# A change to a kernel

A Trainium2 kernel in raw Bass. Each change is traced through the code before it is run; then its result is given, and at the end why.

## The inputs

From the reference program:

~~~python
kernel_name = 'mk_macaron_d4_jaxref_r8_2a4abe'
~~~

The reference program's inputs, by name, type and shape:

~~~text
L0_attn_w: float32 [16, 256, 128]
L0_attn_Wq: float32 [128, 128]
L0_attn_Wk: float32 [128, 128]
L0_attn_Wv: float32 [128, 128]
L0_attn_Wr: float32 [128, 128]
L0_attn_u_bias: float32 [16, 8]
L0_attn_v_bias: float32 [16, 8]
L0_ffn_bn_gamma: float32 [128]
L0_ffn_bn_beta: float32 [128]
L0_ffn_w_q: float32 [2048, 128]
L0_ffn_keys_p: float32 [8, 32, 2, 128]
L0_ffn_down: float32 [8192, 128]
L0_ffn_up: float32 [8192, 128]
L1_attn_W_qkv: float32 [384, 128]
L1_attn_W_o: float32 [128, 128]
L1_ffn_wqkv: float32 [2, 128, 1536]
L1_ffn_q_scale: float32 [2, 64]
L1_ffn_k_scale: float32 [2, 64]
L1_ffn_wo: float32 [2, 512, 128]
L1_ffn_ln_g: float32 [2, 128]
L1_ffn_ln_b: float32 [2, 128]
L1_ffn_w1: float32 [2, 128, 682]
L1_ffn_b1: float32 [2, 682]
L1_ffn_w2: float32 [2, 341, 128]
L1_ffn_b2: float32 [2, 128]
L2_attn_W_q: float32 [128, 128]
L2_attn_W_k: float32 [128, 128]
L2_attn_W_v: float32 [128, 128]
L2_attn_b_q: float32 [128]
L2_attn_b_k: float32 [128]
L2_attn_b_v: float32 [128]
L2_ffn_router_w: float32 [128, 64]
L2_ffn_gate_w: float32 [64, 128, 64]
L2_ffn_up_w: float32 [64, 128, 64]
L2_ffn_down_w: float32 [64, 64, 128]
L2_ffn_shared_gate_w: float32 [128, 64]
L2_ffn_shared_up_w: float32 [128, 64]
L2_ffn_shared_down_w: float32 [64, 128]
L3_attn_latent_queries: float32 [1, 64, 16, 8]
L3_attn_W_k: float32 [128, 128]
L3_attn_W_v: float32 [128, 128]
L3_attn_W_g: float32 [1024, 128]
L3_attn_W_p: float32 [128, 128]
L3_ffn_w_gate: int32 [384, 128]
L3_ffn_w_up: int32 [384, 128]
L3_ffn_w_down: int32 [128, 384]
~~~

## The kernel

This version passes the check below. Parts that the changes do not touch are left out, as marked.

~~~python
from contextlib import ExitStack
import numpy as np
import concourse.bass as bass
from concourse import mybir
F32 = mybir.dt.float32
I32 = mybir.dt.int32
U32 = mybir.dt.uint32
ALU = mybir.AluOpType
ACT = mybir.ActivationFunctionType
AX = mybir.AxisListType.X
ds = bass.ds
P = 128
D = 128
NB = 16
L = 256
# ... lines 16 to 55 left out
    turn = np.zeros((D, 2, L))
# ... lines 57 to 79 left out
    half = np.arange(0, 64, 2, dtype=f)
    inv = (1.0 / 10000.0 ** (half / f(64))).astype(f).astype(np.float64)
    base = ((half + 0.4 * 64) / (1.4 * 64)).astype(np.float64)
# ... lines 83 to 105 left out
    return eng.dma_start(dst, src, allow_slow_non_contiguous=True).then_inc(sem, 16)
# ... lines 107 to 110 left out
        turned = ph.ps("turned", [P, NBLK, BLK])
        loaded = [ph.sem(f"loaded{q}") for q in range(4)]
        turned_up = ph.sem("turned_up")
        rows = x.rearrange("b (u p) c -> p (b u) c", p=P)
# ... lines 115 to 139 left out
        rows = ph.sb("rows", [P, NT, D])
        turned = ph.ps("turned", [P, NBLK, BLK])
# ... lines 142 to 175 left out
        at = [slice(s * BLK, (s + 1) * BLK) for s in range(NBLK)]
# ... lines 177 to 180 left out
        src = hs if learned else X
# ... lines 182 to 242 left out
    scale = D ** -0.5
# ... lines 244 to 247 left out
        S, E = ph.sb("S", [P, 2, L]), ph.sb("E", [P, 2, L])
        ET = ph.sb("ET", [P, 2, 2, P])
        least, total, share = (ph.sb(n, [P, 2]) for n in ("least", "total", "share"))
# ... lines 251 to 254 left out
        SC, TU = ph.ps("SC", [P, 2, 512]), ph.ps("TU", [P, 2, 512])
# ... lines 256 to 258 left out
        sm = {n: ph.sem(n) for n in names}
# ... lines 260 to 320 left out
                    dve.tensor_copy(xs[:, :], XN[:, seq]).then_inc(sm["staged"], 1)
# ... lines 322 to 349 left out
def head_attention(nc, tag, kind, R, XN, A, W, ident):
    nh, width, strip, ostrip, scale = HEADS[kind], WIDTH[kind], STRIP, OUT_STRIP[kind], SCALE[kind]
# ... lines 352 to 356 left out
    keys = (lambda t: L) if kind == "rel" else (lambda t: P * (t + 1))
# ... lines 358 to 361 left out
    with Phase(nc, tag) as ph:
# ... lines 363 to 365 left out
        S, E = ph.sb("S", [P, RS, L]), ph.sb("E", [P, RE, L])
        ET = ph.sb("ET", [P, RT, 2, P])
        least, total, share = (ph.sb(n, [P, 2 * NU]) for n in ("least", "total", "share"))
        oT = ph.sb("oT", [P, GO, L])
        PJ = ph.ps("PJ", [P, 2, 512])
        SC = ph.ps("SC", [P, NSC, 512])
        TU = ph.ps("TU", [P, NTU, 512])
        OT = ph.ps("OT", [P, 2, 512])
        wq, wk, wv = (ph.sb(n, [P, VW]) for n in ("wq", "wk", "wv"))
        wo = ph.sb("wo", [P, GO, D])
# ... lines 376 to 380 left out
            qk, rest1, rest2 = (ph.sb(n, [P, 2, L]) for n in ("qk", "rest1", "rest2"))
            part = ph.sb("part", [P, 3, 2, L], BF)
# ... lines 383 to 385 left out
        if kind == "rel":
            qv = ph.sb("qv", [P, 2, L])
            TP = ph.ps("TP", [P, 512])
            ub, vb = ph.sb("ub", [P, 1]), ph.sb("vb", [P, 1])
            wr = ph.sb("wr", [P, nh, 2, P])
            turn = ph.sb("turn", [P, 2, L])
# ... lines 392 to 409 left out
        sm = {n: ph.sem(n) for n in names}
# ... lines 411 to 429 left out
        with nc.Block() as block:
# ... lines 431 to 490 left out
                def stage(q):
                    if not isinstance(q, int) or q > 0:
                        pool.wait_ge(sm["v_made"], q)
                        pool.sem_inc(sm["passed"], 1)
                    pool.tensor_copy(xs[:, :], XN[:, ds(q * L, L)]).then_inc(sm["staged"], 1)
# ... lines 496 to 501 left out
                def split(q):
                    n = 5 * q
                    pool.wait_ge(sm["qk_ready"], q + 1)
                    if not isinstance(q, int) or q > 0:
                        pool.wait_ge(sm["spread_made"], G * q)
                    pool.sem_inc(sm["passed"], 1)
                    pool.tensor_copy(part[:, 0, :, :], qk[:, :, :]).then_inc(sm["split"], 1)
                    pool.wait_ge(sm["split"], n + 1)
                    pool.tensor_tensor(rest1[:, :, :], qk[:, :, :], part[:, 0, :, :], ALU.subtract).then_inc(sm["split"], 1)
                    pool.wait_ge(sm["split"], n + 2)
                    pool.sem_inc(sm["passed"], 1)
                    pool.tensor_copy(part[:, 1, :, :], rest1[:, :, :]).then_inc(sm["split"], 1)
                    pool.wait_ge(sm["split"], n + 3)
                    pool.tensor_tensor(rest2[:, :, :], rest1[:, :, :], part[:, 1, :, :], ALU.subtract).then_inc(sm["split"], 1)
                    pool.wait_ge(sm["split"], n + 4)
                    pool.sem_inc(sm["passed"], 1)
                    pool.tensor_copy(part[:, 2, :, :], rest2[:, :, :]).then_inc(sm["split"], 1)
# ... lines 519 to 523 left out
                        pool.tensor_tensor(qk[:, :, :], parts[:, 0, :, :], parts[:, 1, :, :], ALU.add).then_inc(sm["qk_ready"], 1)
# ... lines 525 to 547 left out
                def body(g, j):
                    if kind == "rel":
                        rel_step(g, j)
                    prepare(*ahead(g, j))
# ... lines 552 to 698 left out
                def body(g, j):
                    if kind == "rel" and j % 2 == 0:
                        make_a(j // 2 + 1, 2 * nh * g)
                    score(g, j)
                    if j >= turn_lag:
                        turn_up(g, j - turn_lag)
                    if j >= value_lag:
                        value(g, j - value_lag)
                    prepare(*ahead(g, j))
                    if j >= NU:
                        epilogue(*behind(g, j))
# ... lines 710 to 719 left out
            def _(act):
# ... lines 721 to 752 left out
                def raise_up(g, j):
# ... lines 754 to 758 left out
                    act.activation(E[:, j % RE, 0:nk], S[:, j % RS, 0:nk], ACT.Exp, bias=least[:, at:at + 1],
                                   scale=-1.0, accum_out=total[:, at:at + 1]).then_inc(sm["exped"], 1)
                def share_out(g, j):
                    n, nk, at = units(g, j), keys(j % 2), j % (2 * NU)
                    act.wait_ge(sm["summed"], n + 1)
                    act.activation(E[:, j % RE, 0:nk], E[:, j % RE, 0:nk], ACT.Copy,
                                   scale=share[:, at:at + 1]).then_inc(sm["shared"], 1)
# ... lines 766 to 772 left out
                def body(g, j):
                    prepare(*ahead(g, j))
                    if j % NU == NU // 2 + value_lag:
                        copy_output(2 * g + j // NU, 0)
                    if j >= NU and j % NU == value_lag:
                        copy_output(2 * g + j // NU - 1, 1)
                    if j >= exp_lag:
                        raise_up(g, j - exp_lag)
                    if kind == "win":
                        if j >= share_lag:
                            share_out(g, j - share_lag)
                    elif j >= turn_lag:
                        copy_turned(g, j - turn_lag)
                steps(act, prepare, body)
            @block.vector
            def _(dve):
                dve.sem_inc(sm["added"], 1)
# ... lines 790 to 794 left out
                def stage(q):
                    dve.tensor_copy(xs[0:64, :], XN[0:64, ds(q * L, L)])
                    dve.tensor_copy(xs[64:P, 1:L], XN[64:P, ds(q * L, L - 1)]).then_inc(sm["staged"], 1)
                def split(q, n):
                    if n == 0:
                        dve.wait_ge(sm["qk_ready"], q + 1)
                        if not isinstance(q, int) or q > 0:
                            dve.wait_ge(sm["spread_made"], G * q)
                    else:
                        dve.wait_ge(sm["split"], 5 * q + n)
                    whole, rest = (qk, rest1, rest2)[n // 2], (rest1, rest2, None)[n // 2]
                    if n % 2 == 0:
                        dve.tensor_copy(part[:, n // 2, :, :], whole[:, :, :]).then_inc(sm["split"], 1)
                    else:
                        dve.tensor_tensor(rest[:, :, :], whole[:, :, :], part[:, n // 2, :, :], ALU.subtract).then_inc(sm["split"], 1)
                def prepare(q, parity, s):
                    later = not isinstance(q, int) or q > 0
                    if small and s == 14:
                        dve.wait_ge(sm["projected"], q + 1)
                        if kind == "rel":
                            src = PJ[:, 0, :]
                            dve.tensor_scalar(qv[:, parity, :], src[:, 0:L], vb[:, 0:1], None, ALU.add)
                            dve.tensor_scalar(qk[:, 0, :], src[:, 0:L], ub[:, 0:1], None, ALU.add)
                            dve.tensor_copy(qk[:, 1, :], src[:, L:2 * L]).then_inc(sm["qk_ready"], 1)
# ... lines 819 to 851 left out
                        dve.tensor_tensor(R[:, ds(e * L, L)], PJ[:, 0, 0:L], R[:, ds(e * L, L)], ALU.add).then_inc(sm["added"], 1)
# ... lines 853 to 858 left out
                def shift(g, j):
                    n, t = units(g, j), j % 2
                    nk = keys(t)
                    if kind == "rel":
                        dve.wait_ge(sm["bd_ready"], n + 1)
                        add = bd[:, t, :]
                    else:
                        dve.wait_ge(sm["scored"], n + 1)
                        add = mask[:, t, 0:nk]
                    if j >= RS:
                        dve.wait_ge(sm["exped"], n - RS + 1)
                    dve.sem_inc(sm["passed"], 1)
# ... lines 871 to 873 left out
                def copy_turned(g, j):
                    n, nk = units(g, j), keys(j % 2)
                    dve.wait_ge(sm["turned"], n + 1)
                    if j >= RT:
                        dve.wait_ge(sm["valued"], n - RT + 1)
                    dve.tensor_copy(ET[:, j % RT, 0:nk // P, :],
                                    TU[:, j % NTU, 0:nk].rearrange("p (c q) -> p c q", q=P)).then_inc(sm["turned_copied"], 1)
                def share_out(g, j):
                    n, nk, at = units(g, j), keys(j % 2), j % (2 * NU)
                    dve.wait_ge(sm["exped"], n + 1)
                    dve.reciprocal(share[:, at:at + 1], total[:, at:at + 1]).then_inc(sm["summed"], 1)
# ... lines 885 to 887 left out
                    dve.tensor_scalar(E[:, j % RE, 0:nk], E[:, j % RE, 0:nk], share[:, at:at + 1], None,
                                      ALU.mult).then_inc(sm["shared"], 1)
                def mask_products(g, j):
                    n, t = units(g, j), j % 2
                    dve.wait_ge(sm["scored"], n + 1)
# ... lines 893 to 897 left out
                def body(g, j):
                    prepare(*ahead(g, j))
                    if j >= NU:
                        epilogue(*behind(g, j))
                    if j >= shift_lag:
                        shift(g, j - shift_lag)
                    if kind == "rel":
                        mask_products(g, j)
                    if j >= share_lag:
                        share_out(g, j - share_lag)
                    if kind == "win" and j >= turn_lag:
                        copy_turned(g, j - turn_lag)
                    if kind == "rel" and j % 2 == 0:
                        make_parts(j // 2 + 1, 2 * nh * g)
                if kind == "win":
                    dve.wait_ge(sm["cleared"], 1)
                    stage(0)
# ... lines 915 to 918 left out
                for j in range(START):
                    body(0, j)
                with dve.Fori(0, NB // 2) as g:
                    for j in range(START, 2 * NU + START):
                        body(g, j)
def window_attention(nc, tag, R, A, W, ident):
    NH, HD, VW = 8, 64, 512
    BF = mybir.dt.bfloat16
    with Phase(nc, tag) as ph:
        xs = ph.sb("xs", [P, 2, L])
        wq, wk, wv = (ph.sb(n, [P, VW]) for n in ("wq", "wk", "wv"))
        wo = ph.sb("wo", [P, 4, D])
        tab = ph.sb("tab", [P, 2, 2, 2, HD])
        qs = ph.sb("qs", [P, 2, 2, HD])
# ... lines 933 to 936 left out
        sq, m1, m2 = (ph.sb(n, [P, 2, NH, HD]) for n in ("sq", "m1", "m2"))
        ssum, clipped, log, inv, near, fine = (ph.sb(n, [P, 2, 2 * NH]) for n in ("ssum", "clipped", "log", "inv", "near", "fine"))
        qk = ph.sb("qk", [P, 2, 2, NH, HD])
        QKT = ph.sb("QKT", [P, 2, 4, L])
        E0, E1 = ph.sb("E0", [P, NH, P]), ph.sb("E1", [P, NH, L])
        nmax = ph.sb("nmax", [P, 16])
        ETa, ETb = ph.sb("ETa", [P, 4, P]), ph.sb("ETb", [P, 4, P])
        V = ph.sb("V", [P, 2, 2, NH, HD + 1])
        rec = ph.sb("rec", [P, 16])
        O = ph.sb("O", [P, 2, 4, 2, HD])
# ... lines 947 to 962 stand in the diff
                load(sp, wq[:, :], W["q"], sm["loaded"])
                load(sp, wk[:, :], W["k"], sm["loaded"])
                load(sp, wv[:, :], W["v"], sm["loaded"])
                load(sp, wo[:, :, :], W["o"], sm["loaded"])
                load(sp, tab[:, :, :, :, :], A["xpos_rows"], sm["loaded"])
                load(sp, qs[:, :, :, :], W["qk_scale_rows"], sm["loaded"])
                load(sp, band[:, :, :], A["band"], sm["loaded"])
            @block.gpsimd
            def _(pool):
                pool.memset(xs[:, :, :], 0.0).then_inc(sm["cleared"], 1)
                pool.memset(E1[:, :, :], 0.0).then_inc(sm["cleared"], 1)
                pool.memset(V[:, :, :, :, :], 1.0).then_inc(sm["cleared"], 1)
                pool.memset(back[:, :], 10.0 * float(np.log(2.0))).then_inc(sm["back_set"], 1)
                pool.tensor_copy(identb[:, :], ident[:, :]).then_inc(sm["tables"], 1)
                pool.wait_ge(sm["loaded"], loads)
                pool.wait_ge(sm["cleared"], 3)
                for g in range(4):
                    pool.tensor_copy(mask0[:, g, :], band[:, 0, 0:P]).then_inc(sm["tables"], 1)
                for g in range(2):
                    pool.tensor_copy(mask1[:, g, :], band[:, 1, 64:L]).then_inc(sm["tables"], 1)
# ... lines 983 to 1161 stand in the diff
                    act.wait_ge(sm["maxed"], 3 * n + u + 1)
                    heads, w = (4, P) if u == 0 else (2, 192)
                    at = (0, 8, 12)[u]
                    for b in range(2):
                        for g in range(heads):
                            hh = b * heads + g
# ... lines 1168 to 1218 stand in the diff
                        return tab[:, t, d, :, lo:hi].rearrange("p w (o c) -> p w o c", o=1).broadcast_to([P, 2, NH, hi - lo])
                    dve.tensor_tensor(m1[:, :, :, :], src, table(0, 0, HD), ALU.mult)
# ... lines 1221 to 1230 stand in the diff
                    dve.wait_ge(sm["inverted"], 2 * n + t + 1)
                    dve.tensor_tensor(near[:, t, :], inv[:, t, :], inv[:, t, :], ALU.mult).then_inc(sm["doubled"], 1)
# ... lines 1233 to 1239 stand in the diff
                    dve.wait_ge(sm["scored"], 3 * n + u + 1)
                    heads, w = (4, P) if u == 0 else (2, 192)
                    at = (0, 8, 12)[u]
                    src = S[:, :, 0:heads * w].rearrange("p b (g k) -> p b g k", g=heads)
                    dst = nmax[:, at:at + 2 * heads].rearrange("p (b g) -> p b g", b=2)
                    dve.tensor_reduce(dst, src, AX, ALU.max, negate=True).then_inc(sm["maxed"], 1)
# ... lines 1246 to 1301 stand in the diff
    NC = 3
    width = [min(P, HID - c * P) for c in range(NC)]
    U = 2
    with Phase(nc, tag) as ph:
        wg, wu = ph.sb("wg", [P, HID]), ph.sb("wu", [P, HID])
        wd = ph.sb("wd", [P, NC, D])
        gate_on, hid = ph.sb("gate_on", [P, 2, BLK]), ph.sb("hid", [P, U, NC, BLK])
        G, UP = ph.ps("G", [P, 2, BLK]), ph.ps("UP", [P, 2, BLK])
        OUT = ph.ps("OUT", [P, U, BLK])
        names = "loaded weights_ready gate_made up_made gated hidden out_made trip_done".split()
        sm = {n: ph.sem(n) for n in names}
# ... lines 1313 to 1318 left out
        with nc.Block() as block:
            @block.sync
            def _(sp):
                if gelu:
# ... lines 1323 to 1326 left out
                    for dst, o in ((ba, 0), (bg, HID)):
                        load(sp, dst[:, 0:2], W["b1"][o:o + 2 * P].rearrange("(c p) -> p c", p=P), sm["loaded"])
                        load(sp, dst[0:width[2], 2:3], W["b1"][o + 2 * P:o + HID].rearrange("(p c) -> p c", c=1), sm["loaded"])
# ... lines 1330 to 1335 left out
            def _(pe):
# ... lines 1337 to 1339 left out
                with pe.Fori(0, NBLK // U) as g:
                    pe.wait_ge(sm["trip_done"], g + 1)
                    def down(s):
                        pe.wait_ge(sm["hidden"], NC * (U * g + s) + NC)
                        for c in range(NC):
                            last = pe.matmul(OUT[:, s, :], wd[0:width[c], c, :], hid[0:width[c], s, c, :],
                                             start=c == 0, stop=c == NC - 1)
                        last.then_inc(sm["out_made"], 1)
                    for k in range(U * NC):
                        s, c = k // NC, k % NC
                        x = XN[:, ds((U * g + s) * BLK, BLK)]
# ... lines 1351 to 1375 left out
            def _(dve):
                dve.sem_inc(sm["trip_done"], 1)
                dve.wait_ge(sm["loaded"], loads)
                if not gelu:
                    for dst, src in ((wg, ig), (wu, iu)):
                        dve.tensor_scalar(dst[:, :], src[:, :], 1.0 / 127.0, None, ALU.mult).then_inc(sm["weights_ready"], 1)
                    dve.tensor_scalar(wd[:, :, :], idn[:, :, :], 1.0 / 127.0, None, ALU.mult).then_inc(sm["weights_ready"], 1)
                with dve.Fori(0, NBLK // U) as g:
                    def residual(s):
                        dve.wait_ge(sm["out_made"], U * g + s + 1)
                        at = ds((U * g + s) * BLK, BLK)
                        if gelu:
                            o = dve.scalar_tensor_tensor(R[:, at], OUT[:, s, :], b2[:, 0:1], R[:, at], ALU.add, ALU.add)
                        else:
                            o = dve.scalar_tensor_tensor(R[:, at], OUT[:, s, :], 0.5, R[:, at], ALU.mult, ALU.add)
                        if s == U - 1:
                            o.then_inc(sm["trip_done"], 1)
# ... lines 1393 to 1411 left out
def latent_attention(nc, tag, X, XN, A, W, ident):
    scale = 8 ** -0.5
    NP_ = 8
    with Phase(nc, tag) as ph:
# ... lines 1416 to 1431 left out
        PJ, PV = ph.ps("PJ", [P, 512]), ph.ps("PV", [P, 512])
        SC, GA, TR = ph.ps("SC", [P, 2, 512]), ph.ps("GA", [P, 2, 512]), ph.ps("TR", [P, 2, 512])
# ... lines 1434 to 1436 left out
        sm = {n: ph.sem(n) for n in names}
# ... lines 1438 to 1441 left out
        with nc.Block() as block:
# ... lines 1443 to 1527 left out
            def _(act):
                def copy_values(n):
                    act.wait_ge(sm["v_made"], n + 1)
                    act.activation(V[:, :], PV[:, 0:P], ACT.Copy).then_inc(sm["v_copied"], 1)
# ... lines 1532 to 1534 left out
                def exponentials(n):
                    act.wait_ge(sm["s2_made"], n + 1)
                    act.activation(pr[:, :, :], s2[:, :, :], ACT.Exp).then_inc(sm["s_exped"], 1)
                    act.wait_ge(sm["g1_made"], 4 * n + 4)
                    act.activation(g2[:, 1, :, :], g1[:, 1, :, :], ACT.Exp, scale=scale).then_inc(sm["g_exped"], 1)
# ... lines 1540 to 1559 left out
                dve.sem_inc(sm["added"], 1)
                dve.wait_ge(sm["loaded"], loads)
                def stage(q):
                    if not isinstance(q, int):
                        dve.wait_ge(sm["g_made"], 4 * q)
                    dve.tensor_copy(xs[:, :], XN[:, ds(q * L, L)]).then_inc(sm["staged"], 1)
                    for n in range(2):
                        o = dve.tensor_copy(xopen[:, n, :], XN[:, ds(q * L + n * P, 64)])
                    o.then_inc(sm["staged"], 1)
# ... lines 1569 to 1615 left out
                    dve.tensor_tensor(X[:, at], PJ[:, 0:L], X[:, at], ALU.add).then_inc(sm["added"], 1)
def product_key_experts(nc, tag, X, XN, A, W, ident, eps):
    NH, NK, E = 8, 32, 1024
    U = 2
    NU = U * NH
    RING, W_RING = 8, 4
    with Phase(nc, tag) as ph:
        wq = ph.sb("wq", [P, 16, P])
        keys = ph.sb("keys", [P, 2, NH, NK])
# ... lines 1625 to 1635 left out
        S, sg, w = ph.sb("S", [P, RING, E]), ph.sb("sg", [P, RING, E]), ph.sb("w", [P, W_RING, E])
# ... lines 1637 to 1641 left out
        OUT = ph.ps("OUT", [P, 512])
        names = ("loaded stats moments sds invs scales negs affine fused_made fused_ready normed sim_made sim_copied "
                 "tops cands bests summed sigm weighed w_turned h_made h_on mixed out_made added passed").split()
        sm = {n: ph.sem(n) for n in names}
# ... lines 1646 to 1675 left out
                    pe.wait_ge(sm["normed"], tile + 1)
# ... lines 1677 to 1742 left out
                dve.sem_inc(sm["added"], 1)
# ... lines 1744 to 1793 left out
                    dve.scalar_tensor_tensor(X[:, at], OUT[:, 0:U * P], 0.5, X[:, at], ALU.mult, ALU.add).then_inc(sm["added"], 1)
NE, CAP = 64, 64
NPAIRS = NE // 2
def routed_experts(nc, tag, X, XN, A, W, ident, rows_dram):
    NPAIR = NE // 2
    with ExitStack() as keep:
        place = keep.enter_context(nc.sbuf_tensor(f"{tag}_place", [P, NT, NE], F32))
        vals = keep.enter_context(nc.sbuf_tensor(f"{tag}_vals", [P, NT, NPAIR, 3], F32))
# ... lines 1802 to 1813 left out
        rows = ph.sb("rows", [P, U, P])
# ... lines 1815 to 1818 left out
        before = ph.sb("before", [P, 2, NE])
# ... lines 1820 to 1822 left out
        sm = {n: ph.sem(n) for n in names}
# ... lines 1824 to 1932 left out
        R = 6
        hot = ph.sb("hot", [P, R, GE * CAP], BF)
        part = ph.sb("part", [P, NT, NPAIRS, 9], BF)
# ... lines 1936 to 1940 left out
        sm = {n: ph.sem(n) for n in names}
# ... lines 1942 to 1953 left out
                dve.tensor_copy(p9[:, :, 0:3], v3).then_inc(sm["split"], 1)
                dve.wait_ge(sm["split"], 1)
                dve.tensor_tensor(r1, v3, p9[:, :, 0:3], ALU.subtract).then_inc(sm["split"], 1)
                dve.wait_ge(sm["split"], 2)
                dve.tensor_copy(p9[:, :, 3:6], r1).then_inc(sm["split"], 1)
                dve.wait_ge(sm["split"], 3)
                dve.tensor_tensor(r2, r1, p9[:, :, 3:6], ALU.subtract).then_inc(sm["split"], 1)
                dve.wait_ge(sm["split"], 4)
                dve.tensor_copy(p9[:, :, 6:9], r2).then_inc(sm["split"], 1)
# ... lines 1963 to 2010 left out
        sm = {n: ph.sem(n) for n in names}
# ... lines 2012 to 2093 left out
        R = 4
        hot = ph.sb("hot", [P, R, BLK], BF)
        part = ph.sb("part", [P, 3, NPAIR, P], BF)
# ... lines 2097 to 2102 left out
        sm = {n: ph.sem(n) for n in names}
# ... lines 2104 to 2293 left out
~~~

## The check

Each version is built for the chip and then run in the instruction-level simulator with its race detector on. The run must end, and the outputs must be finite and agree with the reference within bounds. A version can fail by a data race, a semaphore race, a deadlock, NaN or inf, wrong values, a read of memory that it has not written, or a refusal by the build. The simulator fills memory that was never written with NaN and refuses most reads of bytes that still belong to an earlier tile.

## Change 1, to the kernel above

~~~diff
--- before.py
+++ after.py
@@ -947,16 +947,28 @@
         oT = ph.sb("oT", [P, 4, L])
         PJ, S, TU, OV = (ph.ps(n, [P, 2, 512]) for n in ("PJ", "S", "TU", "OV"))
         names = ("loaded cleared tables back_set staged qk_made v_made squared m_made ssummed clipped logged inverted "
-                 "doubled halved refined rotated qk_ready turned_qk v_copied scored maxed exped turned0 turned1 copied0 copied1 valued "
-                 "recips normed final added").split()
+                 "doubled halved refined rotated qk_ready turned_qk v_copied scored maxed exped turned0 turned1 copied0 "
+                 "copied1 valued recips normed final added").split()
         sm = {n: ph.sem(n) for n in names}
         loads = 16 * 7
+        LAST = NB - 1
         flat = (lambda ap: ap.rearrange("p w (h c) -> p w h c", c=HD))
-        def later(n):
-            return not isinstance(n, int) or n > 0
-        FIRST, USES = 2, 6
+        def first(n):
+            return isinstance(n, int) and n == 0
+        def last_one(n):
+            return isinstance(n, int) and n == LAST
         def use(n, k):
-            return FIRST + USES * n + k
+            if first(n) and k == 0:
+                return 2
+            if last_one(n) and k > 3:
+                k -= 1
+            return 1 + 6 * n + k
+        def sequences(engine, body):
+            body(0, 0)
+            with engine.Fori(0, (NB - 2) // 2) as i:
+                for odd in range(2):
+                    body(2 * i + 1 + odd, 1 - odd)
+            body(LAST, LAST % 2)
         with nc.Block() as block:
             @block.sync
             def _(sp):
@@ -983,179 +995,177 @@
                 for t in range(2):
                     pool.tensor_tensor(tab[:, t, :, :, :], tab[:, t, :, :, :], qs[:, :, :, :], ALU.mult).then_inc(sm["tables"], 1)
                 def stage(n, par):
-                    if isinstance(n, int):
-                        pool.wait_ge(sm["tables"], 9)
-                    else:
-                        pool.wait_ge(sm["v_made"], n - 1)
-                        pool.wait_ge(sm["qk_ready"], 2 * n - 1)
                     pool.tensor_copy(xs[0:64, par, :], R[0:64, ds(n * L, L)]).then_inc(sm["staged"], 1)
                     pool.tensor_copy(xs[64:P, par, 1:L], R[64:P, ds(n * L, L - 1)]).then_inc(sm["staged"], 1)
                 def rotate(n, t):
-                    pool.wait_ge(sm["staged"], 4 if isinstance(n, int) else 2 * n + 2 + 2 * t)
                     pool.wait_ge(sm["m_made"], 2 * n + t + 1)
-                    if not isinstance(n, int) or (n > 0):
+                    if not first(n):
                         pool.wait_ge(sm["turned_qk"], 2 * n + t - 1)
                     pool.tensor_tensor(qk[:, t, :, :, :], m1[:, :, :, :], m2[:, :, :, :], ALU.add).then_inc(sm["rotated"], 1)
+                def scale(n, t):
                     pool.wait_ge(sm["rotated"], 2 * n + t + 1)
                     pool.wait_ge(sm["refined"], 2 * n + t + 1)
                     one = qk[:, t, :, :, :].rearrange("p w h c -> p (w h) c")
-                    scale = fine[:, t, :].rearrange("p (h o) -> p h o", o=1).broadcast_to([P, 2 * NH, HD])
-                    pool.tensor_tensor(one, one, scale, ALU.mult).then_inc(sm["qk_ready"], 1)
+                    share = fine[:, t, :].rearrange("p (h o) -> p h o", o=1).broadcast_to([P, 2 * NH, HD])
+                    pool.tensor_tensor(one, one, share, ALU.mult).then_inc(sm["qk_ready"], 1)
+                pool.wait_ge(sm["tables"], 9)
                 stage(0, 0)
                 stage(1, 1)
+                pool.wait_ge(sm["staged"], 4)
                 rotate(0, 0)
+                scale(0, 0)
                 rotate(0, 1)
+                scale(0, 1)
                 rotate(1, 0)
-                with pool.Fori(0, NB // 2) as i:
-                    for par in range(2):
-                        n = 2 * i + par
-                        stage(n + 2, par)
-                        rotate(n + 1, 1)
-                        rotate(n + 2, 0)
+                def sequence(n, par):
+                    if last_one(n):
+                        return
+                    pool.wait_ge(sm["v_made"], n + 1)
+                    pool.wait_ge(sm["rotated"], 2 * n + 3)
+                    stage(n + 2, par)
+                    pool.wait_ge(sm["staged"], 2 * n + 6)
+                    scale(n + 1, 0)
+                    rotate(n + 1, 1)
+                    scale(n + 1, 1)
+                    rotate(n + 2, 0)
+                sequences(pool, sequence)
             @block.tensor
             def _(pe):
                 pe.wait_ge(sm["loaded"], loads)
                 pe.wait_ge(sm["tables"], 9)
                 pe.wait_ge(sm["cleared"], 3)
                 def project(n, par, t):
-                    if t == 0:
-                        pe.wait_ge(sm["staged"], 2 * n + 2)
-                        if later(n):
-                            pe.wait_ge(sm["v_copied"], n)
-                    else:
-                        pe.wait_ge(sm["m_made"], 2 * n + 1)
                     x = xs[:, par, t * P:(t + 1) * P]
+                    pe.wait_ge(sm["staged"], 2 * n + 2)
                     pe.matmul(PJ[:, 0, :], x, wq[:, :], start=True, stop=True)
                     pe.matmul(PJ[:, 1, :], x, wk[:, :], start=True, stop=True).then_inc(sm["qk_made"], 1)
                 def values(n, par):
-                    pe.wait_ge(sm["m_made"], 2 * n + 2)
+                    pe.wait_ge(sm["squared"], 2 * n + 3)
                     for t in range(2):
                         last = pe.matmul(PJ[:, t, :], xs[:, par, t * P:(t + 1) * P], wv[:, :], start=True, stop=True)
                     last.then_inc(sm["v_made"], 1)
                 def score(n, u):
-                    if later(n):
+                    if not (first(n) and u == 0):
                         pe.wait_ge(sm["exped"], 3 * n + u)
-                    elif u > 0:
-                        pe.wait_ge(sm["exped"], u)
                     t, heads, w = (0, 4, P) if u == 0 else (1, 2, 192)
-                    first = 0 if u < 2 else 2
+                    base = 0 if u < 2 else 2
                     for b in range(2):
                         m = mask0[:, :, :] if u == 0 else mask1[:, :, :]
                         pe.matmul(S[:, b, 0:heads * w], identb[:, :], m, start=True, stop=False, skip_group_check=True)
                     for g in range(heads):
                         for b in range(2):
                             rows = slice(64 * b, 64 * b + 64)
-                            last = pe.matmul(S[:, b, g * w:(g + 1) * w], QKT[rows, 0, first + g, t * P:(t + 1) * P],
-                                             QKT[rows, 1, first + g, t * 64:t * 64 + w], start=False, stop=True,
+                            last = pe.matmul(S[:, b, g * w:(g + 1) * w], QKT[rows, 0, base + g, t * P:(t + 1) * P],
+                                             QKT[rows, 1, base + g, t * 64:t * 64 + w], start=False, stop=True,
                                              skip_group_check=True)
                     last.then_inc(sm["scored"], 1)
-                def source(u, k):
-                    if u == 0:
-                        return [E0[:, 4 * k + i, :] for i in range(4)]
-                    return [E1[:, 4 * (u - 1) + 2 * k + i // 2, i % 2 * P:(i % 2 + 1) * P] for i in range(4)]
                 def turn(bank, at, blocks):
                     if not (isinstance(at, int) and at == 0):
                         pe.wait_ge(sm[f"copied{bank}"], at)
                     for i, block_ in enumerate(blocks):
                         last = pe.transpose(TU[:, bank, i * P:(i + 1) * P], block_, ident[:, :])
                     last.then_inc(sm[f"turned{bank}"], 1)
-                    return last
                 def turn_unit(n, u):
                     pe.wait_ge(sm["exped"], 3 * n + u + 1)
-                    if u < 2:
-                        turn(0, use(n, u), source(u, 0))
-                        turn(1, use(n, u), source(u, 1))
-                    else:
-                        turn(1, use(n, 3), source(u, 0))
-                        turn(0, use(n, 4), source(u, 1))
-                def turn_qk(n, t, at1, at0):
+                    for k in range(2):
+                        if u == 0:
+                            blocks = [E0[:, 4 * k + i, :] for i in range(4)]
+                        else:
+                            blocks = [E1[:, 4 * (u - 1) + 2 * k + i // 2, i % 2 * P:(i % 2 + 1) * P] for i in range(4)]
+                        turn(k, use(n, 2 * u), blocks)
+                def turn_qk(n, t, at):
                     pe.wait_ge(sm["qk_ready"], 2 * n + t + 1)
-                    turn(1, at1, [qk[:, t, 0, 2 * g:2 * g + 2, :] for g in range(4)])
-                    turn(0, at0, [qk[:, t, 1, 2 * g:2 * g + 2, :] for g in range(4)])
+                    turn(1, at, [qk[:, t, 0, 2 * g:2 * g + 2, :] for g in range(4)])
+                    turn(0, at, [qk[:, t, 1, 2 * g:2 * g + 2, :] for g in range(4)])
                     pe.sem_inc(sm["turned_qk"], 1)
+                def turn_out(n, at):
+                    pe.wait_ge(sm["normed"], 3 * n + 3)
+                    for t in range(2):
+                        turn(t, at, [O[:, t, g, :, :] for g in range(4)])
+                def output(n, at):
+                    for k in range(2):
+                        pe.wait_ge(sm[f"copied{k}"], at + 1)
+                    for t in range(2):
+                        for g in range(4):
+                            last = pe.matmul(OV[:, 1, t * P:(t + 1) * P], oT[:, g, t * P:(t + 1) * P], wo[:, g, :],
+                                             start=g == 0, stop=g == 3)
+                    last.then_inc(sm["final"], 1)
                 def attend(n, par, u):
                     pe.wait_ge(sm["v_copied"], n + 1)
-                    if u == 0:
-                        pe.wait_ge(sm["added"], n + 1)
                     for k in range(2):
-                        if u < 2:
-                            pe.wait_ge(sm[f"copied{k}"], use(n, u) + 1)
-                        else:
-                            pe.wait_ge(sm[f"copied{1 - k}"], use(n, 3 + k) + 1)
+                        pe.wait_ge(sm[f"copied{k}"], use(n, 2 * u) + 1)
                         ET = (ETa, ETb)[k]
                         if u == 0:
-                            pe.wait_ge(sm["normed"], 4 * n + k + 1)
                             for i in range(4):
                                 last = pe.matmul(OV[:, k, i * 65:(i + 1) * 65], ET[:, i, :], V[:, par, 0, 2 * i + k, :],
                                                  start=True, stop=True)
-                            last.then_inc(sm["valued"], 1)
                         else:
-                            if k == 0:
-                                pe.wait_ge(sm["normed"], 4 * n + u + 2)
                             for g in range(2):
                                 h = 2 * g + k
                                 for c in range(2):
                                     last = pe.matmul(OV[:, u - 1, h * 65:(h + 1) * 65], ET[:, 2 * g + c, :],
                                                      V[:, par, c, 4 * (u - 1) + h, :], start=c == 0, stop=c == 1)
-                            if k == 1:
-                                last.then_inc(sm["valued"], 1)
-                def turn_out(n, t, bank, at):
-                    pe.wait_ge(sm["normed"], 4 * n + 2 * t + 4)
-                    turn(bank, at, [O[:, t, g, :, :] for g in range(4)])
-                def output(n):
-                    pe.wait_ge(sm["copied0"], use(n, 2) + 1)
-                    pe.wait_ge(sm["copied1"], use(n, 5) + 1)
-                    pe.wait_ge(sm["added"], n + 1)
-                    for t in range(2):
-                        for g in range(4):
-                            last = pe.matmul(OV[:, t, 260:388], wo[:, g, :], oT[:, g, t * P:(t + 1) * P], start=g == 0, stop=g == 3)
-                    last.then_inc(sm["final"], 1)
+                    last.then_inc(sm["valued"], 1)
                 project(0, 0, 0)
+                pe.wait_ge(sm["squared"], 1)
                 project(0, 0, 1)
-                values(0, 0)
-                turn_qk(0, 0, 0, 0)
+                pe.wait_ge(sm["squared"], 2)
+                project(1, 1, 0)
+                turn_qk(0, 0, 0)
                 pe.wait_ge(sm["copied0"], 1)
                 pe.wait_ge(sm["copied1"], 1)
                 score(0, 0)
-                project(1, 1, 0)
-                turn_qk(0, 1, 1, 1)
-                with pe.Fori(0, NB // 2) as i:
-                    for par in range(2):
-                        n = 2 * i + par
-                        pe.wait_ge(sm["copied0"], use(n, 0))
-                        pe.wait_ge(sm["copied1"], use(n, 0))
-                        score(n, 1)
+                values(0, 0)
+                turn_qk(0, 1, 1)
+                def sequence(n, par):
+                    pe.wait_ge(sm["copied0"], use(n, 0))
+                    pe.wait_ge(sm["copied1"], use(n, 0))
+                    score(n, 1)
+                    turn_unit(n, 0)
+                    if not last_one(n):
+                        pe.wait_ge(sm["v_copied"], n + 1)
                         project(n + 1, 1 - par, 1)
-                        turn_unit(n, 0)
-                        attend(n, par, 0)
-                        score(n, 2)
+                    if not first(n):
+                        turn_out(n - 1, use(n, 1))
+                    attend(n, par, 0)
+                    score(n, 2)
+                    turn_unit(n, 1)
+                    pe.wait_ge(sm["normed"], 3 * n + 1)
+                    if not first(n):
+                        output(n - 1, use(n, 1))
+                    if not last_one(n):
+                        turn_qk(n + 1, 0, use(n, 3))
+                        pe.wait_ge(sm["squared"], 2 * n + 4)
+                        project(n + 2, par, 0)
+                    attend(n, par, 1)
+                    if not last_one(n):
+                        pe.wait_ge(sm["copied0"], use(n, 3) + 1)
+                        pe.wait_ge(sm["copied1"], use(n, 3) + 1)
+                        score(n + 1, 0)
+                    turn_unit(n, 2)
+                    if not last_one(n):
                         values(n + 1, 1 - par)
-                        turn_unit(n, 1)
-                        attend(n, par, 1)
-                        turn_out(n, 0, 0, use(n, 2))
-                        turn_qk(n + 1, 0, use(n, 2), use(n, 3))
-                        pe.wait_ge(sm["copied1"], use(n, 2) + 1)
-                        pe.wait_ge(sm["copied0"], use(n, 3) + 1)
-                        score(n + 1, 0)
-                        project(n + 2, par, 0)
-                        turn_unit(n, 2)
-                        attend(n, par, 2)
-                        turn_qk(n + 1, 1, use(n, 4), use(n, 5))
-                        turn_out(n, 1, 1, use(n, 5))
-                        output(n)
+                        turn_qk(n + 1, 1, use(n, 5))
+                    if not first(n):
+                        pe.wait_ge(sm["added"], n)
+                    attend(n, par, 2)
+                sequences(pe, sequence)
+                turn_out(LAST, use(LAST, 5))
+                output(LAST, use(LAST, 5))
             @block.scalar
             def _(act):
+                act.preload_act_table_set("natural_log_exp_and_others")
                 act.wait_ge(sm["back_set"], 1)
                 def square(n, t):
-                    act.wait_ge(sm["qk_made"], 2 * n + t + 1)
-                    if later(n) or t > 0:
+                    act.wait_ge(sm["m_made"], 2 * n + t + 1)
+                    if not (first(n) and t == 0):
                         act.wait_ge(sm["ssummed"], 2 * n + t)
                     act.activation(sq[:, :, :, :], flat(PJ[:, :, :]), ACT.Square).then_inc(sm["squared"], 1)
                 def invert(n, t):
                     act.wait_ge(sm["clipped"], 2 * n + t + 1)
                     act.activation(log[:, t, :], clipped[:, t, :], ACT.Ln, scale=2.0 ** 20).then_inc(sm["logged"], 1)
                     act.wait_ge(sm["logged"], 2 * n + t + 1)
-                    if later(n):
+                    if not first(n):
                         act.wait_ge(sm["refined"], 2 * n + t - 1)
                     act.activation(inv[:, t, :], log[:, t, :], ACT.Exp, scale=-0.5, bias=back[:, 0:1]).then_inc(sm["inverted"], 1)
                 def exponentials(n, u):
@@ -1168,51 +1178,53 @@
                             out = E0[:, hh, :] if u == 0 else E1[:, 4 * (u - 1) + hh, 64:L]
                             last = act.activation(out, S[:, b, g * w:(g + 1) * w], ACT.Exp, bias=nmax[:, at + hh:at + hh + 1])
                     last.then_inc(sm["exped"], 1)
-                def copy(at, dst):
-                    act.wait_ge(sm["turned0"], at + 1)
-                    act.activation(dst, TU[:, 0, :].rearrange("p (i c) -> p i c", i=4), ACT.Copy).then_inc(sm["copied0"], 1)
+                def copy(bank, at, dst):
+                    act.wait_ge(sm[f"turned{bank}"], at + 1)
+                    act.activation(dst, TU[:, bank, :].rearrange("p (i c) -> p i c", i=4), ACT.Copy).then_inc(sm[f"copied{bank}"], 1)
                 def copy_values(n, par):
                     act.wait_ge(sm["v_made"], n + 1)
                     act.activation(V[:, par, :, :, 0:HD], flat(PJ[:, :, :]), ACT.Copy).then_inc(sm["v_copied"], 1)
-                def keys(t):
-                    return QKT[:, 1, :, t * P:(t + 1) * P]
-                act.preload_act_table_set("natural_log_exp_and_others")
+                def half(w, t):
+                    return QKT[:, w, :, t * P:(t + 1) * P]
                 act.wait_ge(sm["cleared"], 3)
                 square(0, 0)
                 invert(0, 0)
                 square(0, 1)
-                copy_values(0, 0)
                 invert(0, 1)
-                copy(0, keys(0))
+                copy(0, 0, half(1, 0))
                 exponentials(0, 0)
                 square(1, 0)
-                copy(1, keys(1))
+                copy_values(0, 0)
+                copy(0, 1, half(1, 1))
                 invert(1, 0)
-                with act.Fori(0, NB // 2) as i:
-                    for par in range(2):
-                        n = 2 * i + par
-                        copy(use(n, 0), ETa[:, :, :])
-                        exponentials(n, 1)
+                def sequence(n, par):
+                    copy(0, use(n, 0), ETa[:, :, :])
+                    exponentials(n, 1)
+                    if not first(n):
+                        copy(0, use(n, 1), oT[:, :, 0:P])
+                    if not last_one(n):
                         square(n + 1, 1)
-                        copy(use(n, 1), ETa[:, :, :])
-                        exponentials(n, 2)
+                    copy(0, use(n, 2), ETa[:, :, :])
+                    exponentials(n, 2)
+                    if not last_one(n):
                         invert(n + 1, 1)
+                        copy(1, use(n, 3), half(0, 0))
+                        copy(0, use(n, 3), half(1, 0))
+                        square(n + 2, 0)
+                    copy(0, use(n, 4), ETa[:, :, :])
+                    if not last_one(n):
+                        exponentials(n + 1, 0)
+                        copy(0, use(n, 5), half(1, 1))
                         copy_values(n + 1, 1 - par)
-                        copy(use(n, 2), oT[:, :, 0:P])
-                        copy(use(n, 3), keys(0))
-                        copy(use(n, 4), ETb[:, :, :])
-                        exponentials(n + 1, 0)
-                        square(n + 2, 0)
-                        copy(use(n, 5), keys(1))
                         invert(n + 2, 0)
+                sequences(act, sequence)
+                copy(0, use(LAST, 5), oT[:, :, 0:P])
             @block.vector
             def _(dve):
-                dve.sem_inc(sm["normed"], 2)
-                dve.sem_inc(sm["added"], 1)
                 dve.wait_ge(sm["tables"], 9)
                 def multiply(n, t):
-                    dve.wait_ge(sm["squared"], 2 * n + t + 1)
-                    if later(n) or t > 0:
+                    dve.wait_ge(sm["qk_made"], 2 * n + t + 1)
+                    if not (first(n) and t == 0):
                         dve.wait_ge(sm["rotated"], 2 * n + t)
                     src = flat(PJ[:, :, :])
                     def table(d, lo, hi):
@@ -1221,10 +1233,10 @@
                     dve.tensor_tensor(m2[:, :, :, 0:32], src[:, :, :, 32:HD], table(1, 0, 32), ALU.mult)
                     dve.tensor_tensor(m2[:, :, :, 32:HD], src[:, :, :, 0:32], table(1, 32, HD), ALU.mult).then_inc(sm["m_made"], 1)
                 def sum_squares(n, t):
+                    dve.wait_ge(sm["squared"], 2 * n + t + 1)
                     dve.tensor_reduce(ssum[:, t, :], sq[:, :, :, :].rearrange("p w h c -> p (w h) c"), AX, ALU.add).then_inc(sm["ssummed"], 1)
                     dve.wait_ge(sm["ssummed"], 2 * n + t + 1)
-                    if later(n):
-                        dve.wait_ge(sm["logged"], 2 * n + t - 1)
+                    if not first(n):
                         dve.wait_ge(sm["refined"], 2 * n + t - 1)
                     dve.tensor_scalar(clipped[:, t, :], ssum[:, t, :], 1e-24, None, ALU.max).then_inc(sm["clipped"], 1)
                 def refine(n, t):
@@ -1233,7 +1245,7 @@
                     dve.wait_ge(sm["doubled"], 2 * n + t + 1)
                     dve.scalar_tensor_tensor(near[:, t, :], near[:, t, :], -0.5, clipped[:, t, :], ALU.mult, ALU.mult).then_inc(sm["halved"], 1)
                     dve.wait_ge(sm["halved"], 2 * n + t + 1)
-                    if later(n):
+                    if not first(n):
                         dve.wait_ge(sm["qk_ready"], 2 * n + t - 1)
                     dve.scalar_tensor_tensor(fine[:, t, :], near[:, t, :], 1.5, inv[:, t, :], ALU.add, ALU.mult).then_inc(sm["refined"], 1)
                 def largest(n, u):
@@ -1246,56 +1258,70 @@
                 def copy(at, dst):
                     dve.wait_ge(sm["turned1"], at + 1)
                     dve.tensor_copy(dst, TU[:, 1, :].rearrange("p (i c) -> p i c", i=4)).then_inc(sm["copied1"], 1)
-                def normalize(n, k):
-                    bank = (0, 1, 0, 1)[k]
-                    dst = O[:, 0, :, k, :] if k < 2 else O[:, 1, 2 * (k - 2):2 * (k - 1), :, :].rearrange("p g b c -> p (g b) c")
-                    src = OV[:, bank, 0:260].rearrange("p (h c) -> p h c", c=65)
-                    dve.wait_ge(sm["valued"], 4 * n + k + 1)
-                    dve.reciprocal(rec[:, 4 * k:4 * k + 4], src[:, :, 64]).then_inc(sm["recips"], 1)
-                    dve.wait_ge(sm["recips"], 4 * n + k + 1)
-                    share = rec[:, 4 * k:4 * k + 4].rearrange("p (h o) -> p h o", o=1).broadcast_to([P, 4, HD])
-                    dve.tensor_tensor(dst, src[:, :, 0:HD], share, ALU.mult).then_inc(sm["normed"], 1)
+                def normalize(n, u):
+                    dve.wait_ge(sm["valued"], 3 * n + u + 1)
+                    if u == 0:
+                        src = OV[:, :, 0:260].rearrange("p k (h c) -> p k h c", c=65)
+                        part = rec[:, 0:8].rearrange("p (k h) -> p k h", k=2)
+                        dst = O[:, 0, :, :, :].rearrange("p g k c -> p k g c")
+                        dve.reciprocal(part, src[:, :, :, 64]).then_inc(sm["recips"], 1)
+                        dve.wait_ge(sm["recips"], 3 * n + 1)
+                        share = rec[:, 0:8].rearrange("p (k h o) -> p k h o", k=2, o=1).broadcast_to([P, 2, 4, HD])
+                        dve.tensor_tensor(dst, src[:, :, :, 0:HD], share, ALU.mult).then_inc(sm["normed"], 1)
+                    else:
+                        src = OV[:, u - 1, 0:260].rearrange("p (h c) -> p h c", c=65)
+                        part = rec[:, 4 + 4 * u:8 + 4 * u]
+                        dst = O[:, 1, 2 * (u - 1):2 * u, :, :].rearrange("p g b c -> p (g b) c")
+                        dve.reciprocal(part, src[:, :, 64]).then_inc(sm["recips"], 1)
+                        dve.wait_ge(sm["recips"], 3 * n + u + 1)
+                        share = part.rearrange("p (h o) -> p h o", o=1).broadcast_to([P, 4, HD])
+                        dve.tensor_tensor(dst, src[:, :, 0:HD], share, ALU.mult).then_inc(sm["normed"], 1)
                 def residual(n):
                     dve.wait_ge(sm["final"], n + 1)
-                    at = R[:, ds(n * L, L)].rearrange("p (t c) -> p t c", t=2)
-                    dve.tensor_tensor(at, OV[:, :, 260:388], at, ALU.add).then_inc(sm["added"], 1)
+                    at = R[:, ds(n * L, L)]
+                    dve.tensor_tensor(at, OV[:, 1, 0:L], at, ALU.add).then_inc(sm["added"], 1)
                 def queries(t):
                     return QKT[:, 0, :, t * P:(t + 1) * P]
                 multiply(0, 0)
                 sum_squares(0, 0)
+                refine(0, 0)
                 multiply(0, 1)
-                refine(0, 0)
                 sum_squares(0, 1)
                 refine(0, 1)
                 copy(0, queries(0))
+                multiply(1, 0)
                 largest(0, 0)
-                multiply(1, 0)
+                sum_squares(1, 0)
                 copy(1, queries(1))
-                sum_squares(1, 0)
-                refine(1, 0)
-                with dve.Fori(0, NB // 2) as i:
-                    for par in range(2):
-                        n = 2 * i + par
-                        largest(n, 1)
-                        copy(use(n, 0), ETb[:, :, :])
+                def sequence(n, par):
+                    largest(n, 1)
+                    copy(use(n, 0), ETb[:, :, :])
+                    if not last_one(n):
+                        refine(n + 1, 0)
                         multiply(n + 1, 1)
-                        normalize(n, 0)
-                        normalize(n, 1)
+                    if not first(n):
+                        copy(use(n, 1), oT[:, :, P:L])
+                    normalize(n, 0)
+                    largest(n, 2)
+                    copy(use(n, 2), ETb[:, :, :])
+                    if not last_one(n):
                         sum_squares(n + 1, 1)
-                        largest(n, 2)
-                        copy(use(n, 1), ETb[:, :, :])
-                        normalize(n, 2)
-                        copy(use(n, 2), queries(0))
+                    if not first(n):
+                        residual(n - 1)
+                    if not last_one(n):
                         refine(n + 1, 1)
+                        multiply(n + 2, 0)
+                    normalize(n, 1)
+                    if not last_one(n):
                         largest(n + 1, 0)
-                        copy(use(n, 3), ETa[:, :, :])
-                        multiply(n + 2, 0)
-                        normalize(n, 3)
-                        copy(use(n, 4), queries(1))
+                    copy(use(n, 4), ETb[:, :, :])
+                    if not last_one(n):
                         sum_squares(n + 2, 0)
-                        copy(use(n, 5), oT[:, :, P:L])
-                        residual(n)
-                        refine(n + 2, 0)
+                        copy(use(n, 5), queries(1))
+                    normalize(n, 2)
+                sequences(dve, sequence)
+                copy(use(LAST, 5), oT[:, :, P:L])
+                residual(LAST)
 def gated_ffn(nc, tag, kind, R, XN, W):
     gelu = kind == "gelu"
     HID = 341 if gelu else 384
~~~

### Trace

1. The diff in order:
   - Name list rewrapped. `LAST`, `first`, `last_one`, a new `use` and `sequences` (0 peeled, Fori of 7 trips over 1..14, 15 peeled).
   - Pool: `stage`/`rotate` lose waits, `scale` is split out (`xs`, `qk`, `fine`; staged, rotated, qk_ready).
   - PE: PJ gates move to `squared` and `v_copied`. `turn_unit` uses `use(n, 2u)` on both TU banks. `turn_out` and `output` come one sequence late. `output` now writes `OV[:, 1, ...]` with rewritten operands. valued counts 3 per sequence.
   - ACT: `square` now follows m_made, `copy` takes a bank, and one TU bank 1 copy lands on ACT.
   - DVE: `multiply` now follows qk_made, `normalize` has three units, `residual` reads `OV[:, 1, 0:L]`, and the initial incs of normed and added are removed.

2. Use numbers. Each bank has uses 0 and 1 in the prologue. For n=0, `use(0,0)`=2, k=1 is skipped, and k=2..5 give 3, 4, 5, 6. n=1 gives 7..12, n=14 gives 85..90. n=15 gives 91, 92, 93, then k=4 gives 94 and k=5 gives 95. No number repeats or is missing, since n=15 skips k=3. `turn` waits `copied{bank} >= at`, exactly the copies made before. The numbering holds.

3. copied1 has two incrementers, DVE and ACT (use 3). ACT's copy waits `turned1 >= use(n,3)+1`, and that transpose waited for all earlier copied1. DVE's use 4 is gated likewise through ACT's. Increments therefore never overlap, and each wait is met by one history.

4. PJ. Could square and multiply meet in a bank? `square` waits `m_made >= 2n+t+1`, so ACT reads after DVE. `project(0,0,1)` waits squared 1 and `project(1,1,0)` squared 2. `values(n)` waits 2n+3, the square of (n+1,0), and for n=15 that is 33, reached by `square(16, 0)` in sequence 14. `project(n+1,.,1)` waits `v_copied >= n+1`, and `project(n+2,.,0)` waits 2n+4. Every PJ overwrite has a completed reader in front.

5. Start order for deadlock. PE reaches `project(1,1,0)` after squared 2. DVE passes `multiply(1, 0)` (qk_made 3, rotated 2), then `largest(0, 0)`, and ACT passes `exponentials(0, 0)` then `square(1, 0)` (m_made 3), giving squared 3 for `values(0, 0)`. Then `turn_qk(0,1,1)`, copies, copied 2. In sequence 0: exped 1, turns at 2, v_copied 1, `attend` with copied 3, score 2, turns at 3, normed 1, qk_ready 3 (`refine(1, 0)` comes before it on DVE), squared 4, copied 5, exped 3, squared 5 from `square(2,0)`, qk_ready 4, `attend(0,.,2)`. No cycle appears. At 15, the skipped pieces have no waiters: PE waits normed 48 and copied 96, both reached.

6. Slots. `stage(n+2, par)` waits v_made n+1, the last read of that `xs` half. `ETa`/`ETb` are refilled from transposes issued after the preceding `attend`, and TensorE matmuls complete in program order. Keys half 0 is rewritten at use 3, whose transposes follow `score(n, 2)`. `oT` is refilled only after the previous `output`. `clipped` is guarded by refined 2n+t-1, which came after inverted and so after logged.

7. `qk` at the start: does `rotate(1, 0)` overrun `turn_qk(0, 0, 0)`? It waits turned_qk 1, raised by a bare `pe.sem_inc`, and the Trainium skill's PSUM page says such a sequencer increment is not a completion signal. m_made 3 comes after DVE's copy of turned1, which covers the bank 1 reads of `qk[:, 0, 0]`. `project(1,1,0)` now stands ahead of the turn, so it gives nothing for the bank 0 reads of `qk[:, 0, 1]`. In time, Pool also waits for `multiply(1,0)`, issued after a DVE copy, while four short transposes remain. How the detector treats `pe.sem_inc` is not shown. This stays a possible race, not a certain one. Later trips are covered by the project that follows each turn.

8. OV banks. `turn_out(n-1)` waits normed 3n, so both banks are read out before `attend(n,.,0)`. `output(n-1)` into bank 1 follows normed 3n+1. `attend(n,.,1)` uses bank 0 while residual reads bank 1. `attend(n,.,2)` waits `added >= n`, i.e. residual(n-1). For n=0 normed 1 covers bank 1. No collision.

9. `normalize(n, 0)`: `OV[:, k, i*65...]` holds head 2i+k; dst `O[:,0,:,:,:]` permuted to k, g, c receives it at g=i, b=k. One PSUM tensor input, the other in SBUF. Values agree with the old mapping.

10. `output` orientation. A matmul gives `lhsT.T @ rhs`. The old line was `matmul(OV[:, t, 260:388], wo[:, g, :], oT[:, g, t*P:(t+1)*P])`: `wo.T @ oT`, partitions = the D output features, columns = tokens. The new line is `matmul(OV[:, 1, t*P:(t+1)*P], oT[:, g, t*P:(t+1)*P], wo[:, g, :])`: `oT.T @ wo`, partitions = 128 tokens, columns = features. Both are 128x128, so nothing refuses it.

11. Which layout does the reader expect? `residual` does `R[:, ds(n*L, L)] += OV[:, 1, 0:L]`. `stage` reads `R[0:64, ds(n * L, L)]` and shifts the upper 64 partitions by one column, and `x = xs[:, par, t*P:(t+1)*P]` is the stationary operand against `wq`, contracting over partitions. So `R` has features on partitions and tokens on columns. Is `oT` itself flipped now? It is still the transpose of `O[:, t, g]`, with head channels on partitions and tokens on columns, and `wo` still has channels on partitions. Nothing flips the product back. Element (p, t*128+c) of `R` gets the value for token t*128+p, feature c, instead of token t*128+c, feature p. Each 128x128 block of the attention contribution is added transposed, in all 16 sequences.

12. Weighing. The transposed contribution is certain on every schedule and finite. The start-up `qk` overlap depends on how a bare increment is judged, so it ranks below. Waits and counts otherwise close. The forecast is a run that ends with finite outputs far from the reference.

Verdict before the run: it gives wrong values (chance of passing: 3 in 100).

### Result

The version failed with a data race.

~~~text
RaceCondition: Single-core race (core 0)
WRITE(l1a_att0_qk) without proper synchronization with prior op READ(l1a_att0_qk) which is PE instruction #10725, but this WRITE is only synchronized with PE instructions through #10724.
Prior Instruction I-6867 :  PE Matmult out=[dt.float32@l1a_att0_TU_set:[[1024, 128], [1, 128]]] in=[dt.float32@ident_set:[[128, 128], [1, 128]], dt.float32@l1a_att0_qk_set+512:[[2048, 128], [1, 128]]] start_tensor_calc=True stop_tensor_calc=True is_transpose=True tile_size=(128, 128) tile_position=(0, 0) 
Current Instruction I-6723 :  PL TensorTensor wait:S[l1a_att0_turned_qk]>=1 out=[dt.float32@l1a_att0_qk_set:[[2048, 128], [1, 1024]]] in=[dt.float32@l1a_att0_m1_set:[[1024, 128], [1, 1024]], dt.float32@l1a_att0_m2_set:[[1024, 128], [1, 1024]]] op=AluOpType.add  update:S[l1a_att0_rotated]++1
~~~

## Why change 1 failed

Another version passed the same check. Against the failing version (the hunks that bear on the fault; 2 others are left out):

~~~diff
--- before.py
+++ after.py
@@ -997,10 +997,10 @@
                 def stage(n, par):
                     pool.tensor_copy(xs[0:64, par, :], R[0:64, ds(n * L, L)]).then_inc(sm["staged"], 1)
                     pool.tensor_copy(xs[64:P, par, 1:L], R[64:P, ds(n * L, L - 1)]).then_inc(sm["staged"], 1)
-                def rotate(n, t):
+                def rotate(n, t, turned):
                     pool.wait_ge(sm["m_made"], 2 * n + t + 1)
                     if not first(n):
-                        pool.wait_ge(sm["turned_qk"], 2 * n + t - 1)
+                        pool.wait_ge(sm["turned0"], turned)
                     pool.tensor_tensor(qk[:, t, :, :, :], m1[:, :, :, :], m2[:, :, :, :], ALU.add).then_inc(sm["rotated"], 1)
                 def scale(n, t):
                     pool.wait_ge(sm["rotated"], 2 * n + t + 1)
@@ -1012,11 +1012,11 @@
                 stage(0, 0)
                 stage(1, 1)
                 pool.wait_ge(sm["staged"], 4)
-                rotate(0, 0)
+                rotate(0, 0, 0)
                 scale(0, 0)
-                rotate(0, 1)
+                rotate(0, 1, 0)
                 scale(0, 1)
-                rotate(1, 0)
+                rotate(1, 0, 1)
                 def sequence(n, par):
                     if last_one(n):
                         return
@@ -1077,7 +1077,6 @@
                     pe.wait_ge(sm["qk_ready"], 2 * n + t + 1)
                     turn(1, at, [qk[:, t, 0, 2 * g:2 * g + 2, :] for g in range(4)])
                     turn(0, at, [qk[:, t, 1, 2 * g:2 * g + 2, :] for g in range(4)])
-                    pe.sem_inc(sm["turned_qk"], 1)
                 def turn_out(n, at):
                     pe.wait_ge(sm["normed"], 3 * n + 3)
                     for t in range(2):
@@ -1087,7 +1086,7 @@
                         pe.wait_ge(sm[f"copied{k}"], at + 1)
                     for t in range(2):
                         for g in range(4):
-                            last = pe.matmul(OV[:, 1, t * P:(t + 1) * P], oT[:, g, t * P:(t + 1) * P], wo[:, g, :],
+                            last = pe.matmul(OV[:, 1, t * P:(t + 1) * P], wo[:, g, :], oT[:, g, t * P:(t + 1) * P],
                                              start=g == 0, stop=g == 3)
                     last.then_inc(sm["final"], 1)
                 def attend(n, par, u):
~~~

The message names Pool's `rotate(1, 0)`, which adds into `qk[:, 0, :, :, :]` after `turned_qk >= 1`. The PE read is at `qk_set+512`. One `t` slice is 1024 elements and one `w` half is 512, so this is `qk[:, 0, 1]`, block 0, the first of the four TU bank 0 transposes of `turn_qk(0, 0, 0)`.

`turned_qk` is raised by a bare `pe.sem_inc`. The message's own rule gives that wait no credit for PE #10725. The other route is turned1, DVE's `copy(0, queries(0))`, `multiply(1, 0)`, then m_made 3. It covers only the bank 1 transposes, so #10724 is likely the last of them.

The old kernel had the same bare increment. There `project(1, 1, 0)` stood after the first `turn_qk`, and m_made 3 depended on it through qk_made and squared. Matmuls complete in program order, so that project covered the reads. The change moved it ahead of the turn.

The repair waits on `turned0`, attached to the last bank 0 transpose, with value 1 for `rotate(1, 0)`, and drops the bare increment. That is a cure.

The Trainium skill's PSUM page says a sequencer increment can fire while the matmul is in flight. The chip is therefore unprotected too, though whether the write would arrive early enough was not run.

The trace in hindsight. Step 7 found the exact pair, then called it "a possible race, not a certain one" because "How the detector treats `pe.sem_inc` is not shown". Step 12 ranked it below wrong values. The error is weighing a missing order by time ("four short transposes remain"). The check fails on accesses that nothing orders, and step 7 had already cited the PSUM page's rule that such an increment signals no completion. It had also shown that turned1 reaches only bank 1 and that the moved project gives nothing. Those three facts decide the race, and it comes in the prologue, before any output is compared.

Step 7's claim for later trips holds: m_made 2n+4 and 2n+5 each depend on a project issued after the turn concerned.

Steps 10 and 11 named a second fault, the transposed output. The code supports it, but the failing run stopped earlier, so its effect was not run. The passing version does not have it: `wo[:, g, :]` is stationary again and `oT` moving.

To carry over. When a PE matmul is moved across a block of reads guarded only by a bare `pe.sem_inc`, check whether that matmul's completion was the real order for the next writer. If the next writer waits, directly or through other engines, for no engine-attached increment that covers the last read, and no PE drain stands between that read and the bare increment, forecast a race whatever the timing slack.
